# A change to a kernel

A Trainium2 kernel in raw Bass for eight cores. Each change is traced through the code before it is run; then its result is given, and at the end why.

## The inputs

From the reference program:

~~~python
kernel_name = 'mk_recurrent_d2_jaxref_1024_1cded3'
~~~

The reference program's inputs, by name, type and shape, before any split over the cores:

~~~text
L0_attn_x: float32 [8, 2048, 1024]
L0_attn_Wq: float32 [16, 64, 1024]
L0_attn_bq: float32 [16, 64]
L0_attn_Wk: float32 [16, 64, 1024]
L0_attn_bk: float32 [16, 64]
L0_attn_Wv: float32 [16, 64, 1024]
L0_attn_bv: float32 [16, 64]
L0_ffn_w_gate: float32 [2816, 1024]
L0_ffn_w_up: float32 [2816, 1024]
L0_ffn_w_down: float32 [1024, 2816]
L1_attn_norm_w: float32 [1024]
L1_attn_A_w: float32 [1024, 1024]
L1_attn_A_b: float32 [1024]
L1_attn_B_w: float32 [1024, 1024]
L1_attn_C_w: float32 [1024, 1024]
L1_attn_D_w: float32 [1024, 1024]
L1_attn_out_w: float32 [1024, 1024]
L1_attn_out_b: float32 [1024]
L1_ffn_norm_weight: float32 [1024]
L1_ffn_gate_w: float32 [8, 1024]
L1_ffn_w1: float32 [8, 2048, 1024]
L1_ffn_b1: float32 [8, 2048]
L1_ffn_w2: float32 [8, 1024, 2048]
L1_ffn_b2: float32 [8, 1024]
~~~

## The kernel

This version passes the check below. Parts that the changes do not touch are left out, as marked.

~~~python
import numpy as np
import ml_dtypes
import concourse.bass as bass
import concourse.mybir as mybir
from concourse.bass_types import AP
from concourse.bass_utils import run_bass_kernel_spmd
F32 = mybir.dt.float32
BF16 = mybir.dt.bfloat16
I32 = mybir.dt.int32
U16 = mybir.dt.uint16
AF = mybir.ActivationFunctionType
ALU = mybir.AluOpType
AX = mybir.AxisListType
B, S, D = 8, 2048, 1024
NT = S // 128
ND = D // 128
H, HD = 16, 64
NP = H // 2
FFN_I = 2816
MOE_H = 2048
NE = 8
class _NullInst:
    def then_inc(self, *a, **k):
        return self
class _NullEng:
    def __getattr__(self, name):
        def f(*a, **k):
            return _NullInst()
        return f
class Ctr:
    def __init__(self, handle):
        self.h = handle
        self.v = 0
    def bump(self, n=1):
        self.v += n
        return self.v
# ... lines 37 to 39 left out
        self.which = which
# ... lines 41 to 53 left out
        def _(e):
            narrative(Prog("sync", e, sems))
        @block.gpsimd
        def _(e):
            narrative(Prog("gpsimd", e, sems))
        @block.tensor
        def _(e):
            narrative(Prog("tensor", e, sems))
        @block.vector
        def _(e):
            narrative(Prog("vector", e, sems))
        @block.scalar
        def _(e):
            narrative(Prog("scalar", e, sems))
def alloc_sems(nc, names):
    return {n: nc.semaphore(n).__enter__() for n in names}
SEM_NAMES = ["sx0", "sx1", "sw0", "sw1", "sw2", "sw3", "gw0", "gw1", "gw2",
             "gw3", "gpd", "sac", "sb2", "ted", "ved", "sed", "std0", "std1",
             "stx0", "stx1", "pod", "scs", "zfs", "tal"]
SEM_GROUPS = {"rings": 8, "wfs": 3, "xts": 8, "xrs": 3, "b2s": 2, "oss": 2, "gas": 4,
              "fin": 4, "xld": 4, "xtr": 4, "rowl": 3, "qbo": 3, "wqk": 2,
              "wvl": 1, "cst": 2, "sot": 2, "wdt": 1, "sld": 1, "xml": 1, "x1o": 1,
              "nwl": 1, "zst": 1, "tst": 1, "zld": 4, "wfl": 4, "owl": 2, "x2l": 4}
SEM_NAMES += [f"{g}{i}" for g, n in SEM_GROUPS.items() for i in range(n)]
class _NSWrap:
    def __init__(self, nc, pfx):
        self._nc = nc
        self._pfx = pfx
    def alloc_sbuf_tensor(self, name, shape, dtype, **kw):
        return self._nc.alloc_sbuf_tensor(self._pfx + name, shape, dtype, **kw)
    def alloc_sbuf_tensor_at(self, name, shape, dtype, **kw):
        return self._nc.alloc_sbuf_tensor_at(self._pfx + name, shape, dtype, **kw)
    def __getattr__(self, a):
        return getattr(self._nc, a)
def phase_barrier(p):
    ctrs = [getattr(p, n) for n in SEM_NAMES]
    for eng in (p.te, p.ve, p.se, p.gp, p.sy):
        for c in ctrs:
            if c.v > 0:
                eng.wait_ge(c.h, c.v)
def strided_ap(t, offset, dims):
    base = t[:].ap[0]
    return AP(t[:].tensor, t[:].offset + offset, [list(base)] + [list(d) for d in dims])
def done_by(inst, ctr, n=1):
    inst.then_inc(ctr.h, n)
    return (ctr, ctr.bump(n))
def after(eng, *tokens):
    for t in tokens:
        if t is not None:
            eng.wait_ge(t[0].h, t[1])
def make_shared(nc, base):
    at = [(base + 31) // 32 * 32]
    sh = {}
    for name, rows, cols, dtype, size in (
            ("ident", 128, 128, BF16, 2), ("identf", 128, 128, F32, 4),
            ("maskd", 128, 128, BF16, 2), ("ones", 128, 128, BF16, 2),
            ("tri", 128, 128, BF16, 2), ("bqs", 128, 8, F32, 4), ("bks", 128, 8, F32, 4),
            ("rs", 128, 8, F32, 4), ("bst", 128, 48, F32, 4), ("mv", 128, 2 * NT, F32, 4),
            ("rstd", 128, NT, F32, 4), ("c0", 128, NT, F32, 4), ("kon", 128, 8, F32, 4),
            ("bm", 128, 64, F32, 4), ("rc", 128, 64, F32, 4),
            ("mv1", 128, 2 * NT, F32, 4), ("rstd1", 128, NT, F32, 4),
            ("c01", 128, NT, F32, 4), ("rq", 128, NT, F32, 4), ("nn", 128, 8, F32, 4),
            ("cf", 128, 8, F32, 4), ("b1s", 128, 128, F32, 4), ("abs", 128, 8, F32, 4),
            ("nwa", 128, 8, F32, 4), ("nw2a", 128, 8, F32, 4),
            ("gwf", 128, ND * NE, F32, 4), ("gws", 128, ND * NE, BF16, 2),
            ("rcs", 128, 2 * NE, F32, 4), ("zcol", 128, 1, F32, 4),
            ("wt1", 128, NT, F32, 4), ("wt2", 128, NT, F32, 4), ("ps1", 128, NT, I32, 4),
            ("ps2", 128, NT, I32, 4), ("cnt", 128, 1, F32, 4), ("flag", 128, 1, I32, 4)):
        sh[name] = nc.alloc_sbuf_tensor_at("s_" + name, [rows, cols], dtype, offset=at[0])
        at[0] += (cols * size + 31) // 32 * 32
    return sh, at[0]
def make_l0(nc, dram, pq, sh, wa, pfx="a_"):
    x_h = dram["x"]
    s_h = dram["s0"]
    x1_h = dram["x1"]
    gu_h = dram["wgu"]
    wd_h = dram["wd_flat"]
    wp_h = dram["wd_pre"]
    wp_ = wp_h.ap()
    wd2 = AP(wp_.tensor, wp_.offset, [[FFN_I, D], [1, FFN_I]])
    KB = 1024
    def place(name, shape, dtype, off):
        return nc.alloc_sbuf_tensor_at(pfx + name, shape, dtype, offset=off)
    ident, identf, maskd, ones = sh["ident"], sh["identf"], sh["maskd"], sh["ones"]
    bqs, bks, rs, bst = sh["bqs"], sh["bks"], sh["rs"], sh["bst"]
    mv, rstd, c0, kon = sh["mv"], sh["rstd"], sh["c0"], sh["kon"]
    bm, rc = sh["bm"], sh["rc"]
    mv1, rstd1, c01, rq, nn, cf = (sh["mv1"], sh["rstd1"], sh["c01"], sh["rq"], sh["nn"],
                                   sh["cf"])
    xa = wa + 88 * KB
    ta = xa + 44 * KB
# ... lines 145 to 172 left out
    nw2b = place("nw2b", [128, D], F32, ma + 16 * KB)
    zb = place("zb", [128, D], BF16, ma + 20 * KB)
    tb = place("tb", [128, D], BF16, ma + 22 * KB)
    assert ma + 24 * KB <= ua + 64, (ma + 24 * KB, ua)
    SL = [(s * 512, min(512, FFN_I - s * 512)) for s in range(6)]
    UNITS = [("d", u, 0, 0) for u in range(22)]
# ... lines 179 to 182 left out
    NU = len(UNITS)
    def blocks(ap):
        return ap.rearrange("p (n w) -> p n w", w=16)
    def spread(ap):
        return AP(ap.tensor, ap.offset, [list(ap.ap[0]), list(ap.ap[1]), [0, 16]])
    def pair(t, off, stride, n, w):
        b = t[:]
        return AP(b.tensor, b.offset + off, [list(b.ap[0]), [stride, n], [1, w]])
    def narrative(p, layer1):
        V, A, T, G, Y = p.ve, p.se, p.te, p.gp, p.sy
        given = {}
        nxt = layer1(p, given)
        k_xl, k_xn, k_xT, k_xfree = {}, {}, {}, {}
        def load_x(i):
            after(Y, k_xn.get(i - 4))
            k_xl[i] = done_by(Y.dma_start(out=xt[i % 4][:],
                                          in_=x_h.ap()[i * 128:(i + 1) * 128, :]),
                              p.xld[i % 4], 16)
# ... lines 201 to 205 left out
        def load_wqk(hp, free=None):
            after(G, free)
            k_wqk[hp] = done_by(G.dma_start(
                out=wqk[hp % 2][:], in_=dram["wqk_t"].ap()[hp]), p.wqk[hp % 2], 16)
        def load_wv(g, free=None):
            after(G, free)
            k_wv[g] = done_by(G.dma_start(out=wv[:], in_=dram["wv_t"].ap()[g]),
                              p.wvl0, 16)
# ... lines 214 to 227 left out
        def stats(i):
# ... lines 229 to 243 left out
            k = done_by(G.tensor_tensor(c_, c_, kon[:, 4:5], ALU.mult), p.pod)
            after(A, k, k_xT.get(i - 4))
            k_xn[i] = done_by(A.activation(xnb[i % 4][:], xt[i % 4][:], AF.Identity,
                                           bias=c_, scale=r_), p.sed)
            after(Y, k_xn[i])
            k_xT[i] = done_by(Y.dma_start_transpose(
                out=xnT[:].rearrange("p (j s) -> p j s", j=ND)[:, :, i * 128:(i + 1) * 128],
                in_=xnb[i % 4][:]), p.xtr[i % 4], 16)
# ... lines 252 to 254 left out
        def load_row(u):
            if u >= NU:
                return
            kind, s, gu, r = UNITS[u]
            if kind == "d":
                src = wd_h.ap()[s * 128:(s + 1) * 128, :]
            elif kind == "x":
                src = x_h.ap()[0:128, :]
            else:
                r0 = gu * FFN_I + s * 512 + r * 128
                src = gu_h.ap()[r0:r0 + 128, :]
            after(Y, k_rfree.get(u - 3))
            k_rl[u] = done_by(Y.dma_start(out=row[u % 3][:], in_=src), p.rowl[u % 3], 16)
        def quant(t, q, nb, k_in, k_qb):
# ... lines 269 to 272 left out
            V.drain()
            yield 1.3
            V.tensor_scalar(b_, b_, 2.0 ** 66 / 6.0, 1e-12 * 2.0 ** 66, ALU.mult, ALU.max)
            V.drain()
            V.reciprocal(r_, b_)
            V.drain()
            yield 0.9
            V.scalar_tensor_tensor(blocks(t), blocks(t), 2.0 ** -60, spread(r_),
                                   ALU.mult, ALU.mult)
            V.drain()
            yield 1.35
            q16 = q.bitcast(U16)
            hi = t.bitcast(U16).rearrange("p (n two) -> p n two", two=2)[:, :, 1]
# ... lines 286 to 289 left out
            V.drain()
            yield 1.2
            k_done = done_by(V.scalar_tensor_tensor(
                blocks(q), blocks(q), 2.0 ** 60, spread(b_), ALU.mult, ALU.mult), p.ved)
            V.drain()
            yield 1.35
            return k_read, k_done
        k_wd = []
# ... lines 298 to 301 left out
        def weights():
            for u, (kind, s, gu, r) in enumerate(UNITS):
                n = nq[0]
                nq[0] += 1
                q = qb[n % 3]
                if u + 1 < NU and UNITS[u + 1][0] == "x":
                    x_ = row[(u + 1) % 3]
                    after(A, k_rl[u + 1])
                    k_xin[0] = done_by(A.activation(x_[:], x_[:], AF.Identity,
                                                    bias=c0[:, 0:1], scale=rstd[:, 0:1]),
                                       p.sed)
                k_rfree[u], k = yield from quant(row[u % 3][:], q[:], 64,
                                                 k_xin[0] if kind == "x" else k_rl[u],
                                                 k_qfree.get(n - 3))
# ... lines 316 to 338 left out
        def misc():
            n = nm[0]
            nm[0] += 1
            return 6 + n % 2
# ... lines 343 to 388 left out
        def quarter0(n):
            yield from proj_qk(0, n, 0)
            yield from proj_qk(0, n, 1)
            for i in range(4 * n, 4 * n + 4):
                yield from proj_v(0, i)
# ... lines 394 to 413 left out
        STEPS = [(hp, qt, kc) for hp in range(NP) for qt in range(4)
                 for kc in range(4 * qt + 4)]
        NS = len(STEPS)
        def shape(n):
            hp, qt, kc = STEPS[n]
            c = max(0, kc - 4 * qt) * 128
            return c, 512 - c
# ... lines 421 to 439 left out
        def expo(n):
            c, w = shape(n)
            after(A, k_S[n])
            k_ex[n] = done_by(A.activation(
                pair(ex[n % 3], c, 512, 2, w), pair(pq[2 * (n % 2)], c, 512, 2, w),
                AF.Exp), p.sed)
# ... lines 446 to 458 left out
        def sums_out(u, n):
            after(A, k_av[n], k_tr.get(u - 1))
            A.activation(sT[:, 0:512], pq[4][0:65, :], AF.Identity)
            k_sT[u] = done_by(A.activation(sT[:, 512:1024], pq[5][0:65, :], AF.Identity),
                              p.sed)
# ... lines 464 to 490 left out
        FW = [96 + 64 + 33] + [97] * 5 + [64, 0]
        wt = [0.35 + shape(n)[1] / 512 for n in range(NS)]
        WST = sum(wt[0:40])
# ... lines 494 to 507 left out
        def work(cost):
            spent[1] += cost
            while wleft[0] and spent[0] < spent[1]:
                c = next(wgen, None)
                if c is None:
                    wleft[0] = False
                else:
                    spent[0] += c
# ... lines 516 to 521 left out
        def filler(cost, until=None):
            fcost[1] += cost
            while fleft[0] and (fcost[0] < fcost[1] or (until and not until())):
                c = next(fill, None)
                if c is None:
                    fleft[0] = False
                else:
                    fcost[0] += c
        pend = []
        def step(n, look):
# ... lines 532 to 564 left out
            if pend and pend[0][1] <= n:
                while busy[0] and next(fill, None):
                    pass
                tail(pend.pop(0)[0])
# ... lines 569 to 585 left out
        def load_xr(t):
            if t >= NT:
                return
            r_ = row[(X1 + t) % 3]
            after(Y, k_rfree.get(X1 + t - 3))
            k_xr[t] = done_by(Y.dma_start(out=r_[:], in_=x_h.ap()[t * 128:(t + 1) * 128, :]),
                              p.rowl[(X1 + t) % 3], 16)
        def norm_x(t):
            if t >= NT:
                return
            r_ = row[(X1 + t) % 3]
            after(A, k_xr[t])
            k_xin[t] = done_by(A.activation(r_[:], r_[:], AF.Identity,
                                            bias=c0[:, t:t + 1], scale=rstd[:, t:t + 1]),
                               p.sed)
        k_gu, k_h, k_hT, k_dn, k_g, k_mx, k_x1, k_sl, k_xm = ({} for _ in range(9))
        def quant_x(t):
            n = nq[0]
            nq[0] += 1
            k_rfree[X1 + t], k = yield from quant(row[(X1 + t) % 3][:], qb[n % 3][:], 64,
                                                  k_xin[t], k_qfree.get(n - 3))
            after(Y, k, k_gu.get((t - 2, 5)))
            k_xq[t] = k_qfree[n] = done_by(Y.dma_start_transpose(
                out=xqT[t % 2][:].rearrange("p (j c) -> p j c", j=ND), in_=qb[n % 3][:]),
                p.qbo[n % 3], 16)
            load_xr(t + 3)
        PC = [(0, 1024), (1024, 1024), (2048, 768)]
        def quant_h(t, i):
            n = nq[0]
            nq[0] += 1
            o, w = PC[i]
            k_hq[t, i], k = yield from quant(hh[:, o:o + w], qb[n % 3][:, 0:w], w // 16,
                                             None, k_qfree.get(n - 3))
            after(Y, k, k_dn.get(t - 2))
            k_hT[t, i] = k_qfree[n] = done_by(Y.dma_start_transpose(
                out=hqT[t % 2][:, o:o + w].rearrange("p (j c) -> p j c", c=128),
                in_=qb[n % 3][:, 0:w]), p.qbo[n % 3], 16)
        k_hq = {}
        def gate_up(t, s):
            h0, hw = SL[s]
            b = 2 * ((6 * t + s) % 3)
            prev = (t, s - 3) if s >= 3 else (t - 1, s + 3)
            after(T, k_h.get(prev), k_xq[t])
            if t == 0:
                after(T, *k_ws[s])
                after(T, k_sT[31], k_so[31])
            for gu in range(2):
                o = s * 8192 + gu * ND * hw
                for j in range(ND):
                    inst = T.matmul(pq[b + gu][:, 0:hw], xqT[t % 2][:, j * 128:(j + 1) * 128],
                                    wgu[:, o + j * hw:o + (j + 1) * hw],
                                    start=(j == 0), stop=(j == ND - 1))
            k_gu[t, s] = done_by(inst, p.ted)
            h_ = hh[:, h0:h0 + hw]
            after(A, k_gu[t, s], k_hq.get((t - 1, s // 2)))
            k = done_by(A.activation(h_, pq[b][:, 0:hw], AF.Silu), p.sed)
            after(V, k)
            k_h[t, s] = done_by(V.tensor_tensor(h_, h_, pq[b + 1][:, 0:hw], ALU.mult), p.ved)
            V.drain()
        def down(t, half):
            b = 6 + half
            after(T, k_g.get((t - 1, half)), *(k_hT[t, i] for i in range(3)))
            if t == 0:
                after(T, k_wdT[-1], k_so[31])
            for j in range(22):
                inst = T.matmul(pq[b][:], hqT[t % 2][:, j * 128:(j + 1) * 128],
                                wdT[:, j * D + half * 512:j * D + (half + 1) * 512],
                                start=(j == 0), stop=(j == 21))
            k_dn[t] = done_by(inst, p.ted)
            after(A, k_dn[t], k_x1.get(t - 1), k_xr1.get(t - 1))
            k_g[t, half] = done_by(A.activation(gg[:, half * 512:(half + 1) * 512],
                                                pq[b][:], AF.Silu), p.sed)
        def load_sx(t):
            after(Y, k_mx.get(t - 1))
            if t == 0:
                after(Y, k_st[30], k_st[31], k_gu[0, 0])
                done_by(Y.dma_start(
                    out=nw2b[:], in_=dram["normw2_row"].ap().partition_broadcast(128)),
                    p.nwl0, 16)
            k_sl[t] = done_by(Y.dma_start(out=st[:],
                                          in_=s_h.ap()[t * 128:(t + 1) * 128, :]),
                              p.sld0, 16)
            k_xm[t] = done_by(Y.dma_start(out=xm[:],
                                          in_=x_h.ap()[t * 128:(t + 1) * 128, :]),
                              p.xml0, 16)
        k_cf, k_zs, k_xf, k_ts, k_xr1 = {}, {}, {}, {}, {}
        def mix(t):
            after(V, k_g[t, 0], k_g[t, 1], k_sl[t], k_xm[t])
            V.tensor_tensor(gg[:], gg[:], st[:], ALU.mult)
            V.drain()
            k_mx[t] = done_by(V.tensor_tensor(gg[:], gg[:], xm[:], ALU.add), p.ved)
            V.drain()
            after(Y, k_mx[t])
            k_x1[t] = given["x1", t] = done_by(Y.dma_start(
                out=x1_h.ap()[t * 128:(t + 1) * 128, :], in_=gg[:]), p.x1o0, 16)
            V.bn_stats(bst[:, 0:6], gg[:, 0:512])
            V.bn_stats(bst[:, 6:12], gg[:, 512:1024])
            V.drain()
            k = done_by(V.bn_aggr(mv1[:, 2 * t:2 * t + 2], bst[:, 0:12]), p.ved)
            V.drain()
            mean, var = mv1[:, 2 * t:2 * t + 1], mv1[:, 2 * t + 1:2 * t + 2]
            r_, c_, q_ = rstd1[:, t:t + 1], c01[:, t:t + 1], rq[:, t:t + 1]
            one2 = [list(nn[:].ap[0]), [0, 2]]
            after(G, k, k_kon, k_xr1.get(t - 1))
            k = done_by(G.tensor_tensor(r_, var, kon[:, 0:1], ALU.add), p.pod)
            after(G, k)
            k = done_by(G.tensor_tensor(r_, r_, kon[:, 2:3], ALU.pow), p.pod)
            after(G, k)
            G.tensor_tensor(c_, mean, r_, ALU.mult)
            k = done_by(G.tensor_tensor(nn[:, 4:5], var, r_, ALU.mult), p.pod)
            after(G, k)
            G.tensor_tensor(c_, c_, kon[:, 4:5], ALU.mult)
            k = done_by(G.tensor_tensor(nn[:, 4:5], nn[:, 4:5], r_, ALU.mult), p.pod)
            after(G, k)
            rr = AP(nn[:].tensor, nn[:].offset + 4, one2)
            k = done_by(G.tensor_tensor(nn[:, 0:2], rr, kon[:, 0:2], ALU.add), p.pod)
            after(G, k)
            k = done_by(G.tensor_tensor(nn[:, 2:4], nn[:, 0:2], kon[:, 2:4], ALU.pow), p.pod)
            after(G, k)
            G.tensor_tensor(cf[:, 0:2],
                            AP(r_.tensor, r_.offset, [list(r_.ap[0]), [0, 2]]), nn[:, 2:4], ALU.mult)
            k_cf[t] = done_by(G.tensor_tensor(cf[:, 2:4],
                                              AP(c_.tensor, c_.offset, [list(c_.ap[0]), [0, 2]]),
                                              nn[:, 2:4], ALU.mult), p.pod)
            k = done_by(G.tensor_tensor(q_, nn[:, 0:1], nn[:, 2:3], ALU.mult), p.pod)
            after(G, k)
            given["rq"] = done_by(G.tensor_tensor(q_, q_, nn[:, 3:4], ALU.mult), p.pod)
        def rows(t):
            after(A, k_cf[t], k_zs.get(t - 1))
            k = done_by(A.activation(zb[:], gg[:], AF.Identity, bias=cf[:, 2:3],
                                     scale=cf[:, 0:1]), p.sed)
            after(Y, k)
            k_zs[t] = given["z", t] = done_by(Y.dma_start(
                out=dram["z"].ap()[t * 128:(t + 1) * 128, :], in_=zb[:]), p.zst0, 16)
            after(A, k_xf.get(t - 1))
            k_xr1[t] = done_by(A.activation(xr[:], gg[:], AF.Identity, bias=cf[:, 3:4],
                                            scale=cf[:, 1:2]), p.sed)
            given["rows", t] = k_xr1[t]
        def token_rows(t):
            after(V, k_xr1[t], k_ts.get(t - 1))
            if t == 0:
                after(V, (p.nwl0, 16))
            k_xf[t] = done_by(V.tensor_tensor(tb[:], xr[:], nw2b[:], ALU.mult), p.ved)
            after(Y, k_xf[t])
            k_ts[t] = given["t", t] = done_by(Y.dma_start(
                out=dram["t"].ap()[t * 128:(t + 1) * 128, :], in_=tb[:]), p.tst0, 16)
        def run(gen):
            for _ in gen:
                pass
        def part(gen, cost):
            while cost > 0:
                c = next(gen, None)
                if c is None:
                    return
                cost -= c
        for t in range(1, 4):
            load_xr(t)
        norm_x(1)
        next(nxt)
        for t in range(NT):
            end = t == NT - 1
            gate_up(t, 0)
            if t >= 1:
                run(quant_h(t - 1, 2))
            if t >= 2:
                rows(t - 2)
            gate_up(t, 1)
            given["gu", 1] = k_gu[t, 1]
            if t >= 2:
                token_rows(t - 2)
            if end:
                next(nxt)
            if t + 1 < NT:
                run(quant_x(t + 1))
                norm_x(t + 2)
            gate_up(t, 2)
            given["gu", 2] = k_gu[t, 2]
            if end:
                next(nxt)
            run(quant_h(t, 0))
            gate_up(t, 3)
            given["gu", 3], given["h", 3] = k_gu[t, 3], k_h[t, 3]
            g1 = quant_h(t, 1)
            part(g1, 3.0)
            if t >= 1:
                down(t - 1, 0)
            gate_up(t, 4)
            given["h", 4] = k_h[t, 4]
            run(g1)
            if end:
                next(nxt)
            if t >= 1:
                down(t - 1, 1)
            gate_up(t, 5)
            if t >= 1:
                mix(t - 1)
            load_sx(t)
            if 1 <= t < (SLOTS // 128 + 3) // 4:
                next(nxt)
        run(quant_h(NT - 1, 2))
        rows(NT - 2)
        next(nxt)
        token_rows(NT - 2)
        down(NT - 1, 0)
        down(NT - 1, 1)
        given["dn"] = k_dn[NT - 1]
        given["g"] = k_g[NT - 1, 1]
        mix(NT - 1)
        rows(NT - 1)
        token_rows(NT - 1)
        for _ in nxt:
            pass
    return narrative
def _emit_layernorm(p, xn_out, xtile, stt, eps=1e-5, out2=None):
    p.ve.bn_stats(stt[:, 0:6], xtile[:, 0:512])
    p.ve.bn_stats(stt[:, 6:12], xtile[:, 512:1024])
    p.ve.drain()
    p.ve.bn_aggr(stt[:, 12:14], stt[:, 0:12])
    p.ve.drain()
    p.ve.tensor_scalar(stt[:, 14:15], stt[:, 13:14], eps, None, ALU.add) \
# ... lines 806 to 824 left out
def make_l1_attn(nc, dram, pq, pfx="c_"):
# ... lines 826 to 835 left out
    xt = [nc.alloc_sbuf_tensor(f"xt{i}", [128, D], F32) for i in range(2)]
    xn1t = [nc.alloc_sbuf_tensor(f"xn1t{i}", [128, D], F32) for i in range(2)]
    xn2b = [nc.alloc_sbuf_tensor(f"xn2b{i}", [128, D], BF16) for i in range(2)]
    tmp = nc.alloc_sbuf_tensor("tmp", [128, D], F32)
    xn2T = nc.alloc_sbuf_tensor("xn2T", [128, ND * S], BF16)
    hT = nc.alloc_sbuf_tensor("hT", [128, ND * S], BF16)
    wsl = [nc.alloc_sbuf_tensor(f"wsl{i}", [128, 4 * ND * 128], BF16) for i in range(2)]
    owT = nc.alloc_sbuf_tensor("owT", [128, ND * D], BF16)
    ab_sb = nc.alloc_sbuf_tensor("ab_sb", [128, 8], F32)
    nwb = nc.alloc_sbuf_tensor("nwb", [128, D], F32)
    obb = nc.alloc_sbuf_tensor("obb", [128, D], F32)
    nwr = nc.alloc_sbuf_tensor("nwr", [1, D], BF16)
    obr = nc.alloc_sbuf_tensor("obr", [1, D], BF16)
    onesb = nc.alloc_sbuf_tensor("onesb", [1, 128], BF16)
    ident = nc.alloc_sbuf_tensor("ident_s", [128, 128], BF16)
    stats = nc.alloc_sbuf_tensor("stats", [128, 32], F32)
    ga = nc.alloc_sbuf_tensor("ga", [128, S], F32)
    gb_ = nc.alloc_sbuf_tensor("gb_", [128, S], F32)
    gc = nc.alloc_sbuf_tensor("gc", [128, S], F32)
    gd = nc.alloc_sbuf_tensor("gd", [128, S], F32)
    hs_ = nc.alloc_sbuf_tensor("hs_", [128, S], F32)
    zcol = nc.alloc_sbuf_tensor("zcol", [128, 1], F32)
    s1t = [nc.alloc_sbuf_tensor(f"s1t{i}", [128, D], F32) for i in range(2)]
    def narrative(p):
# ... lines 860 to 967 left out
        for nk in range(ND):
# ... lines 969 to 981 left out
            for w in range(4):
                for ch in range(4):
                    bank = pq[(w * 4 + ch) % 2]
                    if not (nk == 0 and w == 0 and ch < 2):
                        p.te.wait_ge(p.sed.h, se_ev[(w * 4 + ch - 2) % 100]
                                     if False else se_gprev2)
                    for j in range(ND):
# ... lines 989 to 1076 left out
def make_l1_ffn(nc, dram, pq, pfx="d_"):
# ... lines 1078 to 1090 left out
    xt = [nc.alloc_sbuf_tensor(f"xt{i}", [128, D], F32) for i in range(2)]
    tmp = nc.alloc_sbuf_tensor("tmp", [128, D], F32)
    tb = [nc.alloc_sbuf_tensor(f"tb{i}", [128, D], BF16) for i in range(2)]
    tT = nc.alloc_sbuf_tensor("tT", [128, ND * S], BF16)
    acc = nc.alloc_sbuf_tensor("acc", [128, NT * D], F32)
    hTh = nc.alloc_sbuf_tensor("hTh", [128, NHC2 * 512], BF16)
    w1e = nc.alloc_sbuf_tensor("w1e", [128, ND * MOE_H], BF16)
    w2e = nc.alloc_sbuf_tensor("w2e", [128, NHC2 * D], BF16)
    gwTs = nc.alloc_sbuf_tensor("gwTs", [128, ND * NE], BF16)
    b1s = nc.alloc_sbuf_tensor("b1s", [128, 128], F32)
    b2r = nc.alloc_sbuf_tensor("b2r", [1, D], BF16)
    b2b = nc.alloc_sbuf_tensor("b2b", [128, D], F32)
    nwb = nc.alloc_sbuf_tensor("nwb", [128, D], F32)
    nwr = nc.alloc_sbuf_tensor("nwr", [1, D], BF16)
    onesb = nc.alloc_sbuf_tensor("onesb", [1, 128], BF16)
    ident = nc.alloc_sbuf_tensor("ident_s", [128, 128], BF16)
    stats = nc.alloc_sbuf_tensor("stats", [128, 32], F32)
    gl = nc.alloc_sbuf_tensor("gl", [128, NT * NE], F32)
    comb = nc.alloc_sbuf_tensor("comb", [128, NT * NE], F32)
    gsc = nc.alloc_sbuf_tensor("gsc", [128, 16], F32)
# ... lines 1111 to 1405 left out
            p.gp.dma_start(out=o_h.ap()[tc * 128:(tc + 1) * 128, :],
                           in_=otb[sl][:]).then_inc(stg[sl].h, 16)
            stg[sl].bump(16)
        p.sy.wait_ge(p.gw2.h, p.gw2.v)
        p.sy.wait_ge(p.gw3.h, p.gw3.v)
        p.sy.wait_ge(p.std0.h, p.std0.v)
        p.sy.wait_ge(p.std1.h, p.std1.v)
    return narrative
CAP = 640
NBLK = CAP // 128
SLOTS = NE * CAP
HALF = CAP // 2
K0 = 3
def make_l1(nc, dram, pq, sh, wa, pfx="e_"):
    x_h = dram["x1"]
    z_h = dram["z"]
    t_h = dram["t"]
    w_h = dram["wabcd_t"]
    o_h = dram["out"]
    xs_h = dram["xs"]
    os_h = dram["os"]
    w1_h = dram["w1T"]
    w2_h = dram["w2T"]
    b2_h = dram["b2_row"]
    KB = 1024
    def place(name, shape, dtype, off):
        return nc.alloc_sbuf_tensor_at(pfx + name, shape, dtype, offset=off)
    tri, ones, b1s, abs_ = sh["tri"], sh["ones"], sh["b1s"], sh["abs"]
    nwa, nw2a, gwf, gws = sh["nwa"], sh["nw2a"], sh["gwf"], sh["gws"]
    rcs, zcol, rstd, c0, rq = sh["rcs"], sh["zcol"], sh["rstd1"], sh["c01"], sh["rq"]
    wt1, wt2, ps1, ps2 = sh["wt1"], sh["wt2"], sh["ps1"], sh["ps2"]
    cnt, flag = sh["cnt"], sh["flag"]
    W8 = NT * NE
    zT = place("zT", [128, ND * S], BF16, wa)
    wf = [place(f"wf{i}", [128, D], F32, wa + (32 + 4 * i) * KB) for i in range(4)]
    wb = [place(f"wb{i}", [128, 4 * D], BF16, wa + (48 + 8 * i) * KB) for i in range(2)]
    gt = {}
    for k, n in enumerate("abcd"):
        gt[n] = [place(f"g{n}{i}", [128, 512], F32, wa + (64 + 4 * k + 2 * i) * KB)
                 for i in range(2)]
    hT = place("hT", [128, ND * S], BF16, wa + 80 * KB)
    ring = [place(f"ring{i}", [128, 4096], BF16, wa + (112 + 8 * i) * KB) for i in range(8)]
    tall = place("tall", [128, NT * D], BF16, wa + 144 * KB)
    hTe = place("hTe", [128, 16 * CAP], BF16, wa + 176 * KB)
    xTe = [place(f"xTe{i}", [128, ND * CAP], BF16, wa + (96 - 32 * i) * KB) for i in range(2)]
    b2b = [place("b2b0", [128, D], F32, wa + 74 * KB),
# ... lines 1452 to 1463 left out
    def temp(name, cols, dtype, nbytes):
        t = place(name, [128, cols], dtype, tmp[0])
        tmp[0] += nbytes
        return t
# ... lines 1468 to 1476 left out
    def b3(t, n, w):
        b = t[:]
        return AP(b.tensor, b.offset, [list(b.ap[0]), [1, n], [0, w]])
    def r3(t):
        return t[:].rearrange("p (t e) -> p t e", e=NE)
    def rc3(k):
        b = rcs[:]
        return AP(b.tensor, b.offset + k * NE, [list(b.ap[0]), [0, NT], [1, NE]])
    def two_banks(b):
        x = pq[b]
        return AP(x.tensor, x.offset, [list(x.ap[0]), [512, 2], [1, HALF]])
    def narrative(p, l0):
        V, A, T, G, Y = p.ve, p.se, p.te, p.gp, p.sy
# ... lines 1490 to 1494 left out
        V.memset(zcol[:], 0.0)
        yield
        after(V, k_con)
        k_gw = done_by(V.tensor_tensor(
            gws[:].rearrange("p (j e) -> p j e", e=NE),
            gwf[:].rearrange("p (j e) -> p j e", e=NE), b3(nw2a, ND, NE), ALU.mult), p.ved)
        after(A, k_zero)
        xs_rows = xs_h.ap().rearrange("(p r) d -> p r d", p=128)
        zr = zero[:]
        for r in range(0, SLOTS // 128, 4):
            n = min(4, SLOTS // 128 - r)
            k_fill = done_by(A.dma_start(
                out=xs_rows[:, r:r + n, :],
                in_=AP(zr.tensor, zr.offset, [list(zr.ap[0]), [0, n], [1, D]])), p.zfs, 16)
            yield
        k_zT = {}
        for g in range(3):
            after(Y, l0["z", 4 * g + 3], l0["gu", 1])
            k_zT[g] = done_by(Y.dma_start_transpose(
                out=zT[:].rearrange("p (j s) -> p j s", j=ND)[:, :, g * 512:(g + 1) * 512],
                in_=z_h.ap()[g * 512:(g + 1) * 512, :]), p.zld[g], 16)
        yield
        k_wf, k_wm = {}, {}
        k_w, ab_free = {}, {}
        def load_w(nk, free=None):
            for w in range(4):
                after(Y, k_wm.get((nk - 1, w)), free)
                k_wf[nk, w] = done_by(Y.dma_start(out=wf[w][:], in_=w_h.ap()[nk, w]),
                                      p.wfl[w], 16)
        def scale_w(nk, w):
            after(V, k_wf[nk, w])
            if w == 0:
                after(V, ab_free.get(nk - 2))
            k_w[nk] = k_wm[nk, w] = done_by(V.tensor_tensor(
                wb[nk % 2][:, w * D:(w + 1) * D].rearrange("p (j n) -> p j n", j=ND),
                wf[w][:].rearrange("p (j n) -> p j n", j=ND), b3(nwa, ND, 128),
                ALU.mult), p.ved)
        load_w(0, l0["gu", 2])
        yield
        after(V, l0["gu", 3])
        for w in range(4):
            scale_w(0, w)
        yield
        k_bank = {b: l0["h", 3 + b // 2] for b in range(4)}
        k_g = {n: {} for n in "abcd"}
        n_ch = [0]
        k_hT = {}
        carry = {}
        def chunk(nk, ch):
            w_ = wb[nk % 2]
            r = n_ch[0] % 2
            n_ch[0] += 1
            for n, w in (("d", 3), ("b", 1), ("a", 0), ("c", 2)):
                b = "dbac".index(n)
                bank = pq[b]
                after(T, k_bank.get(b), k_w[nk])
                if nk == 0:
                    after(T, k_zT[ch])
                for j in range(ND):
                    inst = T.matmul(bank[:], w_[:, w * D + j * 128:w * D + (j + 1) * 128],
                                    zT[:, j * S + ch * 512:j * S + (ch + 1) * 512],
                                    start=(j == 0), stop=(j == ND - 1))
                k_mm = done_by(inst, p.ted)
                g_ = gt[n][r]
                if n == "b":
                    after(V, k_mm, k_g["d"][r])
                    k_bank[b] = k_g["b"][r] = done_by(V.tensor_tensor(
                        g_[:], bank[:], gt["d"][r][:], ALU.mult), p.ved)
                    V.drain()
                    continue
                if n == "d":
                    after(A, k_mm, k_g["b"].get(r))
                    inst = A.activation(g_[:], bank[:], AF.Sigmoid)
                elif n == "a":
                    after(A, k_mm, k_hT.get(r))
                    inst = A.activation(g_[:], bank[:], AF.Sigmoid, bias=abs_[:, nk:nk + 1])
                else:
                    after(A, k_mm, k_hT.get(r))
                    inst = A.activation(g_[:], bank[:], AF.Sigmoid)
                k_bank[b] = k_g[n][r] = done_by(inst, p.sed)
                if n == "a":
                    after(V, k_g["a"][r])
                    init = zcol[:] if ch == 0 else carry[0]
                    V.tensor_tensor_scan(gt["b"][r][:], gt["a"][r][:], gt["b"][r][:],
                                         init, ALU.mult, ALU.add)
                    carry[0] = gt["b"][r][:, 511:512]
                    V.drain()
                elif n == "c":
                    after(V, k_g["c"][r])
                    k_hT[r] = done_by(V.tensor_tensor(
                        hT[:, nk * S + ch * 512:nk * S + (ch + 1) * 512],
                        gt["c"][r][:], gt["b"][r][:], ALU.mult), p.ved)
            ab_free[nk] = k_mm
        chunk(0, 0)
        load_w(1)
        yield
        for i in range(12, NT):
            after(Y, l0["z", i])
            k_zT[3] = done_by(Y.dma_start_transpose(
                out=zT[:].rearrange("p (j s) -> p j s", j=ND)[:, :, i * 128:(i + 1) * 128],
                in_=z_h.ap()[i * 128:(i + 1) * 128, :]), p.zld3, 16)
        after(Y, l0["t", NT - 1], l0["x1", NT - 1])
        k_tall = done_by(Y.dma_start(
            out=tall[:].rearrange("p (t d) -> p t d", d=D),
            in_=t_h.ap().rearrange("(t p) d -> p t d", p=128)), p.tal, 16)
        piece_tok, piece_free = {}, {}
        piece_next = [0]
        def load_piece():
            k = piece_next[0]
            if k >= 8 * NE:
                return
            piece_next[0] += 1
            e, i = k // 8, k % 8
            if k >= 8:
                after(G, piece_free[k - 8])
            if i < 4:
                d_ = ring[i][:].rearrange("p (j h) -> p j h", j=ND)
                s_ = w1_h.ap()[e].rearrange("(j p) h -> p j h", p=128) \
                    [:, :, i * 512:(i + 1) * 512]
            else:
                q = i - 4
                d_ = ring[i][:].rearrange("p (j d) -> p j d", j=4)
                s_ = w2_h.ap()[e].rearrange("(j p) d -> p j d", p=128) \
                    [:, 4 * q:4 * q + 4, :]
            piece_tok[k] = done_by(G.dma_start(out=d_, in_=s_), p.rings[k % 8], 16)
        after(G, l0["dn"])
        for i in range(4):
            load_piece()
        for ch in range(1, 4):
            chunk(0, ch)
            scale_w(1, ch - 1)
        scale_w(1, 3)
        lgp = pq[6]
        after(T, l0["g"], k_gw)
        for tc in range(NT):
            for j in range(ND):
                inst = T.matmul(lgp[:, tc * NE:(tc + 1) * NE],
                                zT[:, j * S + tc * 128:j * S + (tc + 1) * 128],
                                gws[:, j * NE:(j + 1) * NE],
                                start=(j == 0), stop=(j == ND - 1))
        k_lg = done_by(inst, p.ted)
        def top(src, one, best):
            V.tensor_reduce(best[:], r3(src), axis=AX.X, op=ALU.max)
            V.drain()
            V.tensor_tensor(r3(rk), r3(src), b3(best, NT, NE), ALU.is_equal)
            V.drain()
            V.tensor_tensor(r3(rk), r3(rk), rc3(0), ALU.mult)
            V.drain()
            V.tensor_reduce(mx[:], r3(rk), axis=AX.X, op=ALU.max)
            V.drain()
            V.tensor_tensor(r3(one), rc3(0), b3(mx, NT, NE), ALU.is_equal)
            V.drain()
        load_w(2)
        chunk(1, 0)
        after(V, k_lg, l0["rq"])
        V.tensor_tensor(r3(lg), lgp[:, 0:W8].rearrange("p (t e) -> p t e", e=NE),
                        b3(rq, NT, NE), ALU.mult)
        V.drain()
        top(lg, oh1, m1)
        V.scalar_tensor_tensor(ta[:], oh1[:], -1e30, lg[:], ALU.mult, ALU.add)
        V.drain()
        top(ta, oh2, m2)
        k_m = done_by(V.tensor_tensor(msk[:], oh1[:], oh2[:], ALU.add), p.ved)
        k_d = done_by(V.tensor_tensor(m1[:], m1[:], m2[:], ALU.subtract), p.ved)
        after(A, k_d)
        A.activation(wt1[:], m1[:], AF.Sigmoid)
        k_wt = done_by(A.activation(wt2[:], m1[:], AF.Sigmoid, scale=-1.0), p.sed)
# ... lines 1662 to 1693 left out
        for tc in range(NT):
            for ps in (ps1, ps2):
                k_sc = done_by(G.indirect_dma_start(
                    out=xs_h.ap(), out_offset=bass.IndirectOffsetOnAxis(ps[:, tc:tc + 1], 0),
                    in_=tall[:, tc * D:(tc + 1) * D], in_offset=None,
                    bounds_check=last_slot, oob_is_err=False), p.scs, 16)
        for w in range(2):
            scale_w(2, w)
        for ch in range(2, 4):
            chunk(1, ch)
            scale_w(2, ch)
        for nk in range(2, K0):
            load_w(nk + 1)
            for ch in range(4):
                chunk(nk, ch)
                scale_w(nk + 1, ch)
        k_first = k_hT[(n_ch[0] - 1) % 2]
        k_wfree = k_wm[K0, 3]
        k_xT, k_mm1 = {}, {}
        def load_xT(e):
            if e < NE:
                after(Y, k_mm1.get(e - 2), k_sc if e == 0 else None,
                      k_first if e < 2 else None)
                k_xT[e] = done_by(Y.dma_start_transpose(
                    out=xTe[e % 2][:].rearrange("p (j c) -> p j c", j=ND),
                    in_=xs_h.ap()[e * CAP:(e + 1) * CAP, :]), p.xrs[e % 2], 16)
        k_b2, b2_free = {}, {}
        def load_b2(e):
            after(Y, b2_free.get(e - 2), k_first if e < 2 else None)
            k_b2[e] = done_by(Y.dma_start(
                out=b2b[e % 2][:],
                in_=b2_h.ap()[:, e * D:(e + 1) * D].partition_broadcast(128)),
                p.b2s[e % 2], 16)
        load_b2(0)
        load_xT(0)
        after(G, k_sc)
        for i in range(4):
            load_piece()
        k_h, k_mm2, k_o = {}, {}, {}
        ost_n = [0]
        for e in range(NE):
            if e + 1 < NE:
                load_b2(e + 1)
            load_xT(e + 1)
            after(T, k_xT[e])
            for hc in range(16):
                b = (hc % 2) * 2
                if hc % 4 == 0:
# ... lines 1742 to 1787 left out
                    out=os_h.ap()[s0:s0 + 128, :], in_=o_[:]), p.oss[ost_n[0] % 2], 16)
                ost_n[0] += 1
            b2_free[e] = k_mm2[b]
            for q in range(4):
                piece_free[e * 8 + 4 + q] = k_mm
            for q in range(4):
                load_piece()
        k_moe = k_mm
        k_oall = [k_o[ost_n[0] - 2], k_o[ost_n[0] - 1]]
        k_gy, gb_free, k_xg = {}, {}, {}
        def gather_pair(tc):
            r = tc % 2
            after(Y, k_moe if tc == 0 else None)
            k_xg[tc] = done_by(Y.dma_start(
                out=gy[:, tc * D:(tc + 1) * D], in_=x_h.ap()[tc * 128:(tc + 1) * 128, :]),
                p.xts[tc % 8], 16)
            after(G, *(k_oall if tc == 0 else ()))
            after(G, gb_free.get(tc - 2))
            ks = []
            for n, (ps, buf) in enumerate(((ps1, gb0), (ps2, gb1))):
                ks.append(done_by(G.indirect_dma_start(
                    out=buf[r][:], out_offset=None, in_=os_h.ap(),
                    in_offset=bass.IndirectOffsetOnAxis(ps[:, tc:tc + 1], 0),
                    bounds_check=last_slot, oob_is_err=False), p.gas[2 * r + n], 16))
            return ks
        def gate_tile(tc, ks):
            r = tc % 2
            g_ = gy[:, tc * D:(tc + 1) * D]
            after(A, k_xg[tc])
            k = done_by(A.activation(g_, g_, AF.Identity, bias=c0[:, tc:tc + 1],
                                     scale=rstd[:, tc:tc + 1]), p.sed)
            after(V, k, *ks)
            V.scalar_tensor_tensor(g_, gb0[r][:], wt1[:, tc:tc + 1], g_,
                                   ALU.mult, ALU.add)
            V.drain()
            k_gy[tc] = gb_free[tc] = done_by(V.scalar_tensor_tensor(
                g_, gb1[r][:], wt2[:, tc:tc + 1], g_, ALU.mult, ALU.add), p.ved)
        k_pair = {}
        load_w(K0 + 1, k_oall[0])
        after(Y, k_oall[1])
        for tc in range(2):
            k_pair[tc] = gather_pair(tc)
        seen = [0]
        def gate_step():
            seen[0] += 1
            tc = seen[0] - 3
            if 0 <= tc < NT:
                gate_tile(tc, k_pair[tc])
                if tc + 2 < NT:
                    k_pair[tc + 2] = gather_pair(tc + 2)
        k_ow = {}
        def load_ow(i, free):
            after(G, *free)
            k_ow[i] = done_by(G.dma_start(
                out=ow[i][:].rearrange("p (j n) -> p j n", j=4),
                in_=dram["outwT"].ap()[i * 512:(i + 1) * 512, :]
                .rearrange("(j p) n -> p j n", p=128)), p.owl[i], 16)
        for nk in range(K0, ND):
            if K0 < nk < ND - 1:
                load_w(nk + 1)
            for ch in range(4):
                chunk(nk, ch)
                if nk + 1 < ND:
                    scale_w(nk + 1, ch)
                gate_step()
            if nk == ND - 2:
# ... lines 1854 to 1859 left out
        def load_x(tc):
            if tc < NT:
                after(Y, k_ab if tc % 4 >= 2 else None, k_moe, b2_free[NE - 1],
                      k_x2f.get(tc - 4))
                k_x2[tc] = done_by(Y.dma_start(
                    out=xt2[tc % 4][:], in_=x_h.ap()[tc * 128:(tc + 1) * 128, :]),
                    p.x2l[tc % 4], 16)
# ... lines 1867 to 1870 left out
        for tc in range(NT):
# ... lines 1872 to 1882 left out
            g_ = gy[:, tc * D:(tc + 1) * D]
            after(A, k_gy[tc])
            k_s = done_by(A.activation(g_, g_, AF.Silu), p.sed)
            for half in range(2):
# ... lines 1887 to 1910 left out
_EXT_INPUTS = [
# ... lines 1912 to 1922 left out
_INTERNALS = [("s0", [S, D]), ("x1", [S, D]), ("xn1", [S, D]), ("s1", [S, D]),
              ("os", [SLOTS, D])]
_INTERNALS_BF = [("wd_pre", [FFN_I, D]), ("xs", [SLOTS, D]), ("z", [S, D]), ("t", [S, D])]
def build_fused():
    nc = bass.Bass("TRN2", target_bir_lowering=False)
    dram = {}
    for n, sh in _EXT_INPUTS:
        dram[n] = nc.dram_tensor(n, sh, F32, kind="ExternalInput")
    for n, sh in _INTERNALS:
        dram[n] = nc.dram_tensor(n, sh, F32, kind="Internal")
    for n, sh in _INTERNALS_BF:
        dram[n] = nc.dram_tensor(n, sh, BF16, kind="Internal")
    dram["out"] = nc.dram_tensor("out", [S, D], F32, kind="ExternalOutput")
    psum = nc.alloc_psum_tensor("psum", [128, 4096], F32)
    pq = [psum[:, 512 * i:512 * (i + 1)] for i in range(8)]
    sems = alloc_sems(nc, SEM_NAMES)
    base = nc.sbuf_base
    sh, wa = make_shared(nc, base)
    narrA = make_l0(nc, dram, pq, sh, wa)
    narrE = make_l1(nc, dram, pq, sh, wa)
    nc.sbuf_base = base
    narrC = make_l1_attn(nc, dram, pq)
    nc.sbuf_base = base
    narrD = make_l1_ffn(nc, dram, pq)
    def narrative(p):
        narrA(p, narrE)
        with p.eng.If(p.eng.value_load(sh["flag"][0:1, 0:1])):
            phase_barrier(p)
            narrC(p)
            phase_barrier(p)
            narrD(p)
# ... lines 1954 to 2026 left out
def kernel(**inputs):
    shared, x = _prep_inputs(inputs)
    nc = build_fused()
    maps = [dict(shared, x=np.ascontiguousarray(x[b])) for b in range(B)]
    res = run_bass_kernel_spmd(nc, maps, core_ids=list(range(B)))
    return np.stack([r["out"] for r in res.results])
~~~

## The check

Each version is built for the chip and then run in the instruction-level simulator with its race detector on. The run must end, and the outputs must be finite and agree with the reference within bounds. A version can fail by a data race, a semaphore race, a deadlock, NaN or inf, wrong values, a read of memory that it has not written, or a refusal by the build. The simulator fills memory that was never written with NaN and refuses most reads of bytes that still belong to an earlier tile.

## Change 1, to the kernel above

~~~diff
--- before.py
+++ after.py
@@ -121,7 +121,9 @@
             ("ps2", 128, NT, I32, 4), ("cnt", 128, 1, F32, 4), ("flag", 128, 1, I32, 4)):
         sh[name] = nc.alloc_sbuf_tensor_at("s_" + name, [rows, cols], dtype, offset=at[0])
         at[0] += (cols * size + 31) // 32 * 32
-    return sh, at[0]
+    wa = at[0]
+    sh["zT"] = nc.alloc_sbuf_tensor_at("s_zT", [128, ND * S], BF16, offset=wa)
+    return sh, wa
 def make_l0(nc, dram, pq, sh, wa, pfx="a_"):
     x_h = dram["x"]
     s_h = dram["s0"]
@@ -715,8 +717,15 @@
             k = done_by(A.activation(zb[:], gg[:], AF.Identity, bias=cf[:, 2:3],
                                      scale=cf[:, 0:1]), p.sed)
             after(Y, k)
-            k_zs[t] = given["z", t] = done_by(Y.dma_start(
-                out=dram["z"].ap()[t * 128:(t + 1) * 128, :], in_=zb[:]), p.zst0, 16)
+            if t < NT - 3:
+                k_zs[t] = done_by(Y.dma_start(
+                    out=dram["z"].ap()[t * 128:(t + 1) * 128, :], in_=zb[:]), p.zst0, 16)
+            else:
+                after(Y, k_gu[NT - 1, 1])
+                k_zs[t] = done_by(Y.dma_start_transpose(
+                    out=sh["zT"][:].rearrange("p (j s) -> p j s", j=ND)
+                    [:, :, t * 128:(t + 1) * 128], in_=zb[:]), p.zst0, 16)
+            given["z", t] = k_zs[t]
             after(A, k_xf.get(t - 1))
             k_xr1[t] = done_by(A.activation(xr[:], gg[:], AF.Identity, bias=cf[:, 3:4],
                                             scale=cf[:, 1:2]), p.sed)
@@ -745,16 +754,14 @@
         for t in range(NT):
             end = t == NT - 1
             gate_up(t, 0)
+            if t >= 2:
+                mix(t - 2)
             if t >= 1:
-                run(quant_h(t - 1, 2))
-            if t >= 2:
-                rows(t - 2)
+                load_sx(t - 1)
             gate_up(t, 1)
             given["gu", 1] = k_gu[t, 1]
             if t >= 2:
-                token_rows(t - 2)
-            if end:
-                next(nxt)
+                rows(t - 2)
             if t + 1 < NT:
                 run(quant_x(t + 1))
                 norm_x(t + 2)
@@ -762,7 +769,11 @@
             given["gu", 2] = k_gu[t, 2]
             if end:
                 next(nxt)
+            if t >= 2:
+                token_rows(t - 2)
             run(quant_h(t, 0))
+            if end:
+                next(nxt)
             gate_up(t, 3)
             given["gu", 3], given["h", 3] = k_gu[t, 3], k_h[t, 3]
             g1 = quant_h(t, 1)
@@ -777,19 +788,18 @@
             if t >= 1:
                 down(t - 1, 1)
             gate_up(t, 5)
-            if t >= 1:
-                mix(t - 1)
-            load_sx(t)
+            run(quant_h(t, 2))
             if 1 <= t < (SLOTS // 128 + 3) // 4:
                 next(nxt)
-        run(quant_h(NT - 1, 2))
+        mix(NT - 2)
+        load_sx(NT - 1)
+        next(nxt)
         rows(NT - 2)
-        next(nxt)
-        token_rows(NT - 2)
         down(NT - 1, 0)
         down(NT - 1, 1)
         given["dn"] = k_dn[NT - 1]
         given["g"] = k_g[NT - 1, 1]
+        token_rows(NT - 2)
         mix(NT - 1)
         rows(NT - 1)
         token_rows(NT - 1)
@@ -1415,7 +1425,7 @@
 NBLK = CAP // 128
 SLOTS = NE * CAP
 HALF = CAP // 2
-K0 = 3
+K0 = 4
 def make_l1(nc, dram, pq, sh, wa, pfx="e_"):
     x_h = dram["x1"]
     z_h = dram["z"]
@@ -1436,7 +1446,7 @@
     wt1, wt2, ps1, ps2 = sh["wt1"], sh["wt2"], sh["ps1"], sh["ps2"]
     cnt, flag = sh["cnt"], sh["flag"]
     W8 = NT * NE
-    zT = place("zT", [128, ND * S], BF16, wa)
+    zT = sh["zT"]
     wf = [place(f"wf{i}", [128, D], F32, wa + (32 + 4 * i) * KB) for i in range(4)]
     wb = [place(f"wb{i}", [128, 4 * D], BF16, wa + (48 + 8 * i) * KB) for i in range(2)]
     gt = {}
@@ -1507,13 +1517,6 @@
                 out=xs_rows[:, r:r + n, :],
                 in_=AP(zr.tensor, zr.offset, [list(zr.ap[0]), [0, n], [1, D]])), p.zfs, 16)
             yield
-        k_zT = {}
-        for g in range(3):
-            after(Y, l0["z", 4 * g + 3], l0["gu", 1])
-            k_zT[g] = done_by(Y.dma_start_transpose(
-                out=zT[:].rearrange("p (j s) -> p j s", j=ND)[:, :, g * 512:(g + 1) * 512],
-                in_=z_h.ap()[g * 512:(g + 1) * 512, :]), p.zld[g], 16)
-        yield
         k_wf, k_wm = {}, {}
         k_w, ab_free = {}, {}
         def load_w(nk, free=None):
@@ -1529,8 +1532,17 @@
                 wb[nk % 2][:, w * D:(w + 1) * D].rearrange("p (j n) -> p j n", j=ND),
                 wf[w][:].rearrange("p (j n) -> p j n", j=ND), b3(nwa, ND, 128),
                 ALU.mult), p.ved)
+        k_zT = {}
+        def load_z(g):
+            after(Y, l0["z", 4 * g + 3], l0["gu", 1])
+            k_zT[g] = done_by(Y.dma_start_transpose(
+                out=zT[:].rearrange("p (j s) -> p j s", j=ND)[:, :, g * 512:(g + 1) * 512],
+                in_=z_h.ap()[g * 512:(g + 1) * 512, :]), p.zld[g], 16)
         load_w(0, l0["gu", 2])
         yield
+        load_z(0)
+        yield
+        load_z(1)
         after(V, l0["gu", 3])
         for w in range(4):
             scale_w(0, w)
@@ -1549,7 +1561,7 @@
                 bank = pq[b]
                 after(T, k_bank.get(b), k_w[nk])
                 if nk == 0:
-                    after(T, k_zT[ch])
+                    after(T, k_zT[ch], k_z12 if ch == 3 else None)
                 for j in range(ND):
                     inst = T.matmul(bank[:], w_[:, w * D + j * 128:w * D + (j + 1) * 128],
                                     zT[:, j * S + ch * 512:j * S + (ch + 1) * 512],
@@ -1585,14 +1597,15 @@
                         hT[:, nk * S + ch * 512:nk * S + (ch + 1) * 512],
                         gt["c"][r][:], gt["b"][r][:], ALU.mult), p.ved)
             ab_free[nk] = k_mm
+        load_z(2)
+        after(Y, l0["z", 12])
+        k_z12 = done_by(Y.dma_start_transpose(
+            out=zT[:].rearrange("p (j s) -> p j s", j=ND)[:, :, 1536:1664],
+            in_=z_h.ap()[1536:1664, :]), p.zld3, 16)
         chunk(0, 0)
         load_w(1)
         yield
-        for i in range(12, NT):
-            after(Y, l0["z", i])
-            k_zT[3] = done_by(Y.dma_start_transpose(
-                out=zT[:].rearrange("p (j s) -> p j s", j=ND)[:, :, i * 128:(i + 1) * 128],
-                in_=z_h.ap()[i * 128:(i + 1) * 128, :]), p.zld3, 16)
+        k_zT[3] = l0["z", NT - 1]
         after(Y, l0["t", NT - 1], l0["x1", NT - 1])
         k_tall = done_by(Y.dma_start(
             out=tall[:].rearrange("p (t d) -> p t d", d=D),
@@ -1617,7 +1630,7 @@
                 s_ = w2_h.ap()[e].rearrange("(j p) d -> p j d", p=128) \
                     [:, 4 * q:4 * q + 4, :]
             piece_tok[k] = done_by(G.dma_start(out=d_, in_=s_), p.rings[k % 8], 16)
-        after(G, l0["dn"])
+        after(G, l0["dn"], k_zT[3])
         for i in range(4):
             load_piece()
         for ch in range(1, 4):
@@ -1646,7 +1659,7 @@
             V.drain()
         load_w(2)
         chunk(1, 0)
-        after(V, k_lg, l0["rq"])
+        after(V, k_lg, l0["rq"], l0["t", NT - 1])
         V.tensor_tensor(r3(lg), lgp[:, 0:W8].rearrange("p (t e) -> p t e", e=NE),
                         b3(rq, NT, NE), ALU.mult)
         V.drain()
@@ -1726,7 +1739,7 @@
                 p.b2s[e % 2], 16)
         load_b2(0)
         load_xT(0)
-        after(G, k_sc)
+        after(G, k_sc, k_xT[0])
         for i in range(4):
             load_piece()
         k_h, k_mm2, k_o = {}, {}, {}
@@ -1797,7 +1810,7 @@
         k_gy, gb_free, k_xg = {}, {}, {}
         def gather_pair(tc):
             r = tc % 2
-            after(Y, k_moe if tc == 0 else None)
+            after(Y, k_moe if tc == 0 else k_gy.get(tc - 8))
             k_xg[tc] = done_by(Y.dma_start(
                 out=gy[:, tc * D:(tc + 1) * D], in_=x_h.ap()[tc * 128:(tc + 1) * 128, :]),
                 p.xts[tc % 8], 16)
~~~

### Trace

1. The diff in order.
   - `make_shared`: adds `s_zT` at `wa`, without advancing `wa`.
   - `rows`: tiles t < 13 still go to DRAM z. Tiles 13 to 15 are transposed from `zb` straight into zT, on `zst0`.
   - Main loop: `mix`, `load_sx`, `rows`, `token_rows`, `quant_h(t, 2)` and the `next(nxt)` calls move.
   - `K0` goes from 3 to 4.
   - `make_l1`: `zT = sh["zT"]`. The z loads become `load_z(0..2)` plus `k_z12`, and `k_zT[3]` becomes `l0["z", 15]`.
   - Extra waits: G on `k_zT[3]` and `k_xT[0]`, V on `t[15]`, Y on `k_gy.get(tc - 8)`.

2. Placement of zT. Previously it was `place("zT", ..., wa)`, so the bytes wa to wa+32 KiB are the same. Does the direct transpose overwrite live weights? The `wgu` placement is left out. The existing `l0["gu", 1]` wait treats these bytes as free after `gate_up(15, 1)`, which fits s = 0 and 1 at 8192 elements each, 32 KiB together. `rows(13)` is first called at t = 15, after `gate_up(15, 1)`, so `k_gu[15, 1]` exists, and `after(Y, k_gu[NT - 1, 1])` covers the write. The transpose form matches the one from `xnb`: bf16, 128 partitions, SP queue, SBUF destination.

3. Column coverage. `load_z(0..2)` covers columns 0 to 1535, `k_z12` covers 1536 to 1663, and the direct transposes cover 1664 to 2047. DRAM z is written for t = 0 to 12 and read for exactly 0 to 12. Complete, with no stale read.

4. `zst0` carries both kinds of DMA. Can two be in flight? `rows(t)` has A wait for `k_zs.get(t - 1)` before writing `zb`, and Y waits for that activation. So increments arrive one DMA at a time: z[3] = 64, z[11] = 192, z[12] = 208, z[15] = 256. A wait for 256 implies tiles 13 and 14 too. `k_z12` is a separate wait, and chunk(0, 3) takes both. The Trainium skill's DMA page says that only the full increment means the data landed, and these waits ask for it.

5. Crossbar exclusivity. The Trainium skill's DMA page warns of two transposing streams in flight together. Every printed transpose is issued from Y, so one stream remains.

6. Main loop by hand.
   - t = 0: no mix; `quant_h(0, 2)` comes after `gate_up(0, 5)`.
   - t = 1: `load_sx(0)`, then `down(0, ·)` needing `k_hT[0, 0..2]`, all made at t = 0.
   - t = 2: `mix(0)` uses `k_sl[0]`. `load_sx(1)` waits `k_mx[0]`. `rows(0)` and `token_rows(0)` follow. `down(1, 0)` makes A wait `k_x1[0]` and `k_xr1[0]`, both already traced.
   - t = 15: `mix(13)`, `load_sx(14)`, `rows(13)`, `token_rows(13)`, `down(14, ·)`.
   - Tail: `mix(14)`, `load_sx(15)`, `rows(14)`, `down(15, ·)`, `token_rows(14)`, `mix(15)`, `rows(15)`, `token_rows(15)`.

7. Is `gg` overwritten too early? `down(t-1)` writes it only after `k_x1[t-2]` and `k_xr1[t-2]`. The bn reads of `gg` precede `k_cf`, hence `k_xr1`. `xr` is protected by `k_xf[t-1]`: in the tail `token_rows(14)` precedes `rows(15)`. `cf` is protected by `k_xr1.get(t - 1)` in `mix`. No engine waits for something traced behind its own later work, so no cycle appears.

8. `quant_h(t, 2)` moves forward. Its input `hh[:, 2048:2816]` comes from gate_up s = 4 and 5 on V, with drains. `hqT[t % 2]` is protected by `k_dn.get(t - 2)`, traced in iteration t-1. The qb ring still advances by one per call.

9. Generator count. Printed yields: one after the memset, ten fills, `load_w(0)`, `load_z(0)`, `load_z(1)` with scale, chunk(0, 0). Printed nexts: one before the loop, nine for t = 1 to 9, three at t = 15, one in the tail. So number 11 is the last fill, 12 is `load_w(0, gu 2)` after `gate_up(15, 2)`, 13 is `load_z(0)`, and 14 follows gu 3. Every `given` key exists by then. Lines 1490 to 1494 are left out.

10. Removed waits. Y used to wait for z[12] to z[15] before `k_tall`. It now waits for t[15] and x1[15]. If `tall` lies over `zb`, the z[15] transpose might still read it. `zb` is at `ma + 20 * KB`, and `ma` is in left-out lines, so the overlap cannot be established. z[15] is issued on Y before t[15]. This stays open, as the riskiest ordering. The added G and V waits replace what the old `k_zT[3]` gave those engines.

11. `K0 = 4`. Before the experts, chunks 0 to 3 fill hT bytes 80 to 96 KiB. `xTe[0]` starts at 96 KiB and `xTe[1]` takes 64 to 74 KiB, so the printed buffers clear it exactly. wb parity flips: the scaled weights of nk = 4 stay in wb[0] at 48 to 56 KiB. No printed expert buffer lies there, but lines 1452 to 1463 are left out. Weights 3 and 4 are loaded in the loop over nk = 2 and 3, then 5, 6 and 7 later, each once.

12. Gate steps. Chunks nk = 4 to 7 give 16 calls, so tc = seen - 3 ends at 13; previously 20 calls reached 15. The final loop reads `k_gy[14]` and `k_gy[15]`. Are they made? Lines 1867 to 1870 and 1872 to 1882 are left out and could call `gate_step` again, or not. Printed lines do not decide it. `k_pair[14]` and `k_pair[15]` are issued at tc = 12 and 13.

13. `k_gy.get(tc - 8)`: gather_pair(8) runs at gate_tile(6), after k_gy[0] exists. It orders each reuse of `xts[tc % 8]` and cannot stall.

14. Weighing. All printed dependences hold. The riskiest new access is the direct transpose into zT, closed by `after(Y, k_gu[NT - 1, 1])` and the `k_zs` chain. What remains open is the last two gate tiles, the hidden expert buffers and `zb` against `tall`. None of these is shown to fail, so a pass is forecast with moderate confidence.

Verdict before the run: it passes the check (chance of passing: 64 in 100).

### Result

The version passed the check. It also gave the right result on a Trainium2 chip.

## Why change 1 passed

A near version failed with a semaphore race:

~~~text
SemaphoreRace: SP (I-1222) increments semaphore 140:xts5 from 16 to 32 and is not ordered after Activation (I-36573)'s wait for it >= 16, which can be met by SP (I-1206) (incremented it to 16) and also by this update: on hardware the wait may pass after either.
~~~

From that version to this one:

~~~diff
--- before.py
+++ after.py
@@ -1811,5 +1811,5 @@
         def gather_pair(tc):
             r = tc % 2
-            after(Y, k_moe if tc == 0 else None)
+            after(Y, k_moe if tc == 0 else k_gy.get(tc - 8))
             k_xg[tc] = done_by(Y.dma_start(
                 out=gy[:, tc * D:(tc + 1) * D], in_=x_h.ap()[tc * 128:(tc + 1) * 128, :]),
~~~

The easiest place to break is the reuse of the eight `p.xts[tc % 8]` semaphores after `K0 = 4`. `gather_pair(13)` raises xts5 from 16 to 32, while `gate_tile(5)` makes Activation wait for 16 on it.

With `K0 = 3`, the last `load_w(nk + 1)` ran at nk = 6, before gate call 13. Its `k_wm` waits include the last scaling of weights 6, which Vector does after `gate_tile(5)` at gate call 8. `gather_pair(13)` followed at call 14, so Y was ordered indirectly.

With `K0 = 4`, that load runs before call 9. The scaling it waits for is traced just before call 8, so it covers gate tiles only up to 4, and xts5 is the first reuse left bare. The near version has `after(Y, k_moe if tc == 0 else None)`, and its message names this pair: SP raising xts5 to 32, not ordered after Activation's wait for 16.

The added `k_gy.get(tc - 8)` makes Y wait for `k_gy[5]`. Vector signals that after waiting for the Activation result, which comes after the xts5 wait. The message reports a wait that either of two increments can meet; the later one races only when it is ordered after neither the wait nor the increments that the wait counted. The waits come from the code.

The trace in hindsight. The forecast was right. Step 13 decided it, with "It orders each reuse". It gave no reason why the line became necessary, and step 14 named the direct transpose as the riskiest access instead, so the weakest point went unexplained. One sentence of step 10 is not borne out for G: "The added G and V waits replace what the old `k_zT[3]` gave those engines". In the old code the wait printed before G's first `load_piece` was `l0["dn"]` alone, so no printed wait put G behind the old `k_zT[3]` there. Steps 10, 11 and 12 rested on left-out lines: `zb` against `tall`, expert buffers, and gate tiles 14 and 15. The simulator pass shows no fault from these there, and the separate correct run on a chip supports the values; where the hidden lines place or call things stays unseen.

To carry over. When a loop bound moves work between phases, recheck each semaphore reused in rotation: find which earlier wait ordered the second increment after the first wait, or after the increments that wait counted, and whether it still comes late enough.
